# A change to a kernel

A Trainium2 kernel in Tile for eight cores. Each change is traced through the code before it is run; then its result is given, and at the end why.

## The inputs

From the reference program:

~~~python
kernel_name = 'mk_vit_tower_d1_tok_img1024_r4_9f3988'
~~~

The reference program's inputs, by name, type and shape, before any split over the cores:

~~~text
x: bfloat16 [4, 512, 256, 4]
L0_tok_weight: bfloat16 [256, 4]
L0_tok_weighted_sum: bfloat16 [256, 256]
L0_attn_W_qkv: bfloat16 [256, 768]
L0_attn_b_qkv: bfloat16 [768]
L0_attn_W_proj: bfloat16 [256, 256]
L0_attn_b_proj: bfloat16 [256]
L0_ffn_Wr: bfloat16 [256, 8]
L0_ffn_br: bfloat16 [8]
L0_ffn_W1: bfloat16 [8, 256, 1024]
L0_ffn_b1: bfloat16 [8, 1024]
L0_ffn_W2: bfloat16 [8, 1024, 256]
L0_ffn_b2: bfloat16 [8, 256]
~~~

## The kernel

This version passes the check below. Parts that the changes do not touch are left out, as marked.

~~~python
import contextlib
import numpy as np
import ml_dtypes
from concourse import mybir
import concourse.bass as bass
from concourse.kernels.custom_comms import mesh
from concourse.libnrt import PhysicalAddress, get_dma_mask_from_physical, logical_to_physical_core_id
F = mybir.dt.float32
B = mybir.dt.bfloat16
I32 = mybir.dt.int32
AF = mybir.ActivationFunctionType
OP = mybir.AluOpType
AX = mybir.AxisListType
GROUPS = [list(range(8))]
BF = ml_dtypes.bfloat16
def input_shard_spec():
    return {"x": (("core_a", "core_b"), None, None, None)}
def _slopes():
    s = np.array([2.0 ** (-0.5 * (i + 1)) for i in range(16)], np.float32)
    return s.astype(BF).astype(np.float32)
def _constants():
    sl = _slopes()
# ... lines 23 to 48 left out
def kernel(tc, ins, outs):
# ... lines 50 to 55 left out
    pmask_d = nc.inline_tensor(pmask_np, name="c_pmask")
    xin = ins["x"][:, :, :, :].rearrange("b t i d -> (b t) (i d)")
    with (
        tc.tile_pool(name="sb", bufs=1) as sb,
        tc.tile_pool(name="wk", bufs=2) as wk,
        nc.allow_non_contiguous_dma(reason="small bias vectors"),
        contextlib.ExitStack() as phase,
    ):
        pbig = phase.enter_context(tc.tile_pool(name="pbig", bufs=2, space=bass.MemoryType.PSUM))
        psm = phase.enter_context(tc.tile_pool(name="psm", bufs=2, space=bass.MemoryType.PSUM))
        pacc = phase.enter_context(tc.tile_pool(name="pacc", bufs=2, space=bass.MemoryType.PSUM))
        def big(shape, dt=F):
            return pbig.tile(shape, dt, name="big", tag="big")
        def sm(shape, dt=F):
            return psm.tile(shape, dt, name="sm", tag="sm")
        def acc(shape, dt=F):
            return pacc.tile(shape, dt, name="acc", tag="acc")
        ET = mybir.EngineType
        pid = nc.sync.partition_id()
        half = pid % 2
        identt = sb.tile([128, 128], B, name="identt")
        wsb = sb.tile([128, 2, 256], B, name="wsb")
        wsm = sb.tile([128, 2, 4], B, name="wsm")
        xs = [sb.tile([128, 2, 1024], B, name=f"x{hf}") for hf in range(2)]
        wqkv = sb.tile([128, 2, 768], B, name="wqkv")
        qc = sb.tile([128, 4, 256], B, name="qc")
        kc = sb.tile([128, 4, 512], B, name="kc")
        decay = sb.tile([128, 16, 128], B, name="decay")
        misc = sb.tile([128, 640], B, name="misc")
        bv = sb.tile([128, 2], B, name="bv")
        wproj = sb.tile([128, 2, 256], B, name="wproj")
        bproj = sb.tile([1, 256], B, name="bproj")
        bpc = sb.tile([128, 2], B, name="bpc")
        br = sb.tile([128, 8], B, name="br")
        wr = sb.tile([128, 2, 8], B, name="wr")
        pmask = sb.tile([128, 8], F, name="pmask")
        b1p = sb.tile([128, 1024], B, name="b1p")
        b1T = sb.tile([128, 8, 8], F, name="b1T")
        b2p = sb.tile([128, 256], B, name="b2p")
        w1 = [sb.tile([128, 2, 1024], B, name=f"w1_{e}") for e in range(8)]
        w2 = [sb.tile([128, 8, 256], B, name=f"w2_{e}") for e in range(8)]
        bqkv = ins["L0_attn_b_qkv"]
        junk = sb.tile([128, 512], B, name="junk")
        brow = sb.tile([1, 2, 16, 32], B, name="brow")
        quarter = sb.tile([1, 2], B, name="quarter")
        nc.vector.memset(junk[:], 0.0)
        nc.vector.memset(brow[:], 0.0)
        nc.vector.memset(quarter[:, 0:1], 0.25)
        nc.vector.memset(quarter[:, 1:2], 1.0)
        oT = sb.tile([128, 2, 768], B, name="oT")
        SW = sb.tile([128, 2, 768], B, name="SW")
        nc.vector.memset(b1p[:], 0.0)
        nc.vector.memset(b2p[:], 0.0)
        va = sb.tile([128, 4, 16, 32], B, name="va")
        nc.vector.memset(va[:, :, :, 17:32], 0.0)
        every = [sb.tile([128, 8, 256], B, name=f"every{t}") for t in range(2)]
        wqk = sb.tile([128, 2, 2, 16, 32], B, name="wqk")
        nc.gpsimd.memset(wqk[:], 0.0)
        with tc.manual_schedule(engines={ET.SP}):
            nc.scalar.dma_start(out=identt[:], in_=misc_d[:, 0:128])
            nc.scalar.dma_start(out=wsb[:], in_=ins["L0_tok_weighted_sum"][:, :].rearrange("(b p) i -> p b i", p=128))
            nc.scalar.dma_start(out=wsm[:], in_=ins["L0_tok_weight"][:, :].rearrange("(b p) d -> p b d", p=128))
            nc.sync.dma_start(out=xs[0][:], in_=xin[bass.ds(half * 256, 256), :].rearrange("(t p) f -> p t f", p=128))
            nc.sync.dma_start(out=xs[1][:], in_=xin[bass.ds((1 - half) * 256, 256), :].rearrange("(t p) f -> p t f", p=128))
            nc.scalar.dma_start(out=wqkv[:], in_=ins["L0_attn_W_qkv"][:, :].rearrange("(b p) f -> p b f", p=128))
            nc.sync.dma_start(out=qc[:], in_=qc_d[bass.ds(half, 1), :, :, :].rearrange("o p t q -> p (o t) q"))
            nc.scalar.dma_start(out=brow[:, :, :, 0:16], in_=bqkv[0:512].rearrange("(o w h d) -> o w h d", o=1, w=2, d=16))
            nc.sync.dma_start(out=kc[:], in_=kc_d[:, :, :])
            nc.sync.dma_start(out=bv[:], in_=bqkv[512:768].rearrange("(b p) -> p b", p=128))
            nc.sync.dma_start(out=decay[:], in_=se_d[:, :, :])
            nc.sync.dma_start(out=misc[:, 128:640], in_=misc_d[:, 128:640])
            nc.sync.dma_start(out=wproj[:], in_=ins["L0_attn_W_proj"][:, :].rearrange("(b p) f -> p b f", p=128))
            nc.sync.dma_start(out=bproj[:], in_=ins["L0_attn_b_proj"][:].rearrange("(o c) -> o c", o=1))
            nc.sync.dma_start(out=bpc[:], in_=ins["L0_attn_b_proj"][:].rearrange("(b p) -> p b", p=128))
            nc.sync.dma_start(out=br[:], in_=ins["L0_ffn_br"][:].partition_broadcast(128))
            nc.sync.dma_start(out=wr[:], in_=ins["L0_ffn_Wr"][:, :].rearrange("(b p) e -> p b e", p=128))
            nc.sync.dma_start(out=pmask[:], in_=pmask_d[bass.ds(pid, 1), :, :].rearrange("o p r -> (o p) r"))
            nc.sync.dma_start(out=b1p[0:8, :], in_=ins["L0_ffn_b1"][:, :])
            nc.sync.dma_start(out=b2p[0:8, :], in_=ins["L0_ffn_b2"][:, :])
            for e in range(8):
                nc.sync.dma_start(out=w1[e][:], in_=ins["L0_ffn_W1"][e, :, :].rearrange("(k p) h -> p k h", p=128))
                nc.sync.dma_start(out=w2[e][:], in_=ins["L0_ffn_W2"][e, :, :].rearrange("(k p) h -> p k h", p=128))
        ident = identt[:]
        upper = misc[:, 256:384]
        iota1 = misc[:, 384:640]
        dg = sb.tile([128, 2, 4, 128], B, name="dg")
        wsmf = sb.tile([128, 2, 4], F, name="wsmf")
        wt_hi = sb.tile([128, 2, 4, 256], B, name="wt_hi")
        mhalf = sb.tile([128, 2], F, name="mhalf")
        bqkf = sb.tile([128, 2, 4], F, name="bqkf")
        hnT = sb.tile([128, 2, 512], B, name="hnT")
        hres = sb.tile([128, 2, 256], F, name="hres")
        qa = sb.tile([128, 4, 256], B, name="qa")
        ka = sb.tile([128, 4, 512], B, name="ka")
        wflat = wqk[:].rearrange("p c w h d -> p c w (h d)")
        wbb = sb.tile([128, 2, 128], B, name="wbb")
        ones = sb.tile([128, 128], B, name="ones")
        avg = sb.tile([128, 128], B, name="avg")
        wrc = sb.tile([128, 2, 8], F, name="wrc")
        wrs = sb.tile([128, 2, 2, 8], B, name="wrs")
        wpT = sb.tile([128, 2, 256], B, name="wpT")
        wpr = sb.tile([128, 2, 8], F, name="wpr")
        wprs = sb.tile([128, 2, 2, 8], B, name="wprs")
        wts_ = sb.tile([128, 2, 2, 4, 8], B, name="wts_")
        wtr = sb.tile([128, 2, 4, 8], F, name="wtr")
        wtrs = sb.tile([128, 2, 2, 4, 8], B, name="wtrs")
        lres = sb.tile([128, 2, 8], F, name="lres")
        def token_weights(ib, ob, ps):
            nc.tensor.matmul(ps, wsb[:, ob, ib * 128:(ib + 1) * 128], dg[:, ob], start=True, stop=True)
            return wt_hi[:, ib, :, ob * 128:(ob + 1) * 128]
        xT = {}
        def turn_x(hf, t, copy):
            xp = (sm if hf == 0 else acc)([128, 8, 128], B)
            for ib in range(2):
                for d in range(4):
                    src = xs[hf][:, t, :].rearrange("p (b i d) -> p b i d", b=2, d=4)[:, ib, :, d]
                    nc.tensor.transpose(xp[:, ib * 4 + d, :], src, ident)
            xT[hf, t] = sb.tile([128, 8, 128], B, name=f"xT{hf}{t}")
            copy(xT[hf, t][:], xp[:])
        hps, hns, pads = {}, {}, {}
        stat = {}
        def tokens(hf, t, pool, c0=0, c1=8):
            if c0 == 0:
                if hf == 1:
                    pads[t] = pool([128, 512])
                    hps[hf, t] = pads[t][:, 0:256]
                else:
                    hps[hf, t] = pool([128, 256])
            hp = hps[hf, t]
            for c in range(c0, c1):
                nc.tensor.matmul(hp[:], xT[hf, t][:, c, :], wt_hi[:, c // 4, c % 4, :], start=(c == 0), stop=(c == 7), skip_group_check=True)
        def moments(hf, t):
            hp = hps[hf, t]
            st = wk.tile([128, 6], F, name="st")
            mv = wk.tile([128, 2], F, name="mv")
            rstd = wk.tile([128, 1], F, name="rstd")
            nc.vector.bn_stats(st[:], hp[:])
            nc.vector.bn_aggr(mv[:], st[:])
            nc.vector.tensor_scalar(rstd[:], mv[:, 1:2], 1e-5, None, op0=OP.add)
            nc.gpsimd.tensor_tensor(rstd[:], rstd[:], mhalf[:, 0:1], op=OP.pow)
            stat[hf, t] = mv, rstd
        def moments1():
            st = wk.tile([128, 2, 6], F, name="st1")
            mv = wk.tile([128, 2, 2], F, name="mv1")
            rstd = wk.tile([128, 2], F, name="rstd1")
# ... lines 201 to 211 left out
        def normal(hf, t, act=False):
            hp, (mv, rstd) = hps[hf, t], stat[hf, t]
            hn = wk.tile([128, 256], B, name="hn")
            if act:
                nb = wk.tile([128, 1], F, name="nb")
                nc.vector.scalar_tensor_tensor(nb[:], mv[:, 0:1], -1.0, rstd[:], op0=OP.mult, op1=OP.mult)
                nc.scalar.activation(hn[:], hp[:], AF.Identity, bias=nb[:], scale=rstd[:])
            else:
                nc.vector.tensor_scalar(hn[:], hp[:], mv[:, 0:1], rstd[:], op0=OP.subtract, op1=OP.mult)
            hns[hf, t] = hn
        tps = {}
        def turn_h(hf, t, out=True):
            tps[hf, t] = tp = (big if hf == 0 else sm)([128, 2, 128], B)
            for cb in range(2):
                nc.tensor.transpose(tp[:, cb, :], hns[hf, t][:, cb * 128:(cb + 1) * 128], ident)
            if out:
                evacuate_h(hf, t)
        def evacuate_h(hf, t):
            c0 = hf * 256 + t * 128
            nc.vector.tensor_copy(hnT[:, :, c0:c0 + 128], tps[hf, t][:])
        def queries(t, pool=sm):
            ps = pool([128, 256])
            for cb in range(2):
                nc.tensor.matmul(ps[:], wflat[:, cb, 0, t * 128:(t + 1) * 128], hnT[:, cb, 0:256], start=(cb == 0), stop=(cb == 1))
            nc.vector.scalar_tensor_tensor(qa[:, t, :], ps[:], bqkf[:, 0, t:t + 1], qc[:, t, :], op0=OP.add, op1=OP.add)
        def keys(hf, t, pool=sm, act=False):
            ps = pool([128, 256])
            cs = slice(hf * 256, hf * 256 + 256)
            if act:
                nc.tensor.matmul(ps[:], ident, kc[:, t, cs], start=True, stop=False)
            for cb in range(2):
                nc.tensor.matmul(ps[:], wflat[:, cb, 1, t * 128:(t + 1) * 128], hnT[:, cb, cs], start=(cb == 0 and not act), stop=(cb == 1))
            if act:
                nc.scalar.activation(ka[:, t, cs], ps[:], AF.Identity, bias=bqkf[:, 1, t:t + 1])
                return
            nc.vector.scalar_tensor_tensor(ka[:, t, cs], ps[:], bqkf[:, 1, t:t + 1], kc[:, t, cs], op0=OP.add, op1=OP.add)
        def values(hf, copy):
            ps = sm([128, 2, 256])
            for t in range(2):
                for cb in range(2):
                    c0 = hf * 256 + t * 128
                    nc.tensor.matmul(ps[:, t, :], hnT[:, cb, c0:c0 + 128], wqkv[:, cb, 512:768], start=(cb == 0), stop=(cb == 1))
            copy(va[:, hf * 2:hf * 2 + 2, :, 0:16], ps[:].rearrange("p t (h d) -> p t h d", d=16))
        pv, pw = [], []
        pts = {}
        def router_weights():
            tp = sm([128, 2, 256], B)
            for a in range(2):
                for b in range(2):
                    nc.tensor.transpose(tp[:, b, a * 128:(a + 1) * 128], wproj[:, a, b * 128:(b + 1) * 128], ident)
            nc.vector.tensor_copy(wpT[:], tp[:])
        def expert_bias():
            for hb in range(8):
                nc.tensor.matmul(pads[1][:, 256 + hb * 8:264 + hb * 8], b1p[0:8, hb * 128:(hb + 1) * 128], identt[0:8, 0:8], start=False, stop=True, skip_group_check=True)
            for cb in range(2):
                nc.tensor.matmul(pads[1][:, 320:328], avg[:], wr[:, cb, :], start=False, stop=(cb == 1), skip_group_check=True)
        def output_bias():
            for cb in range(2):
                nc.tensor.matmul(pads[0][:, 256:512], bv[:, cb:cb + 1].to_broadcast([128, 128]), wproj[:, cb, :], start=False, stop=False, skip_group_check=True)
            nc.tensor.matmul(pads[0][:, 256:512], ones[0:1, :], bproj[:], start=False, stop=True, skip_group_check=True)
        def evacuate_bias():
            nc.vector.tensor_copy(obias[:], pads[0][:, 256:512])
            nc.vector.tensor_copy(b1T[:].rearrange("p h e -> p (h e)"), pads[1][:, 256:320])
            for cb in range(2):
                nc.vector.tensor_tensor(wrc[:, cb, :], wr[:, cb, :], pads[1][:, 320:328], op=OP.subtract)
            nc.vector.tensor_copy(wrs[:, :, 0, :], wrc[:])
            nc.vector.tensor_tensor(wrs[:, :, 1, :], wrc[:], wrs[:, :, 0, :], op=OP.subtract)
        def residual_fold():
            wt = wk.tile([128, 2, 4, 8], F, name="wt")
            nc.vector.tensor_tensor(wt[:], wsm[:].unsqueeze(3).to_broadcast([128, 2, 4, 8]), wrc[:].unsqueeze(2).to_broadcast([128, 2, 4, 8]), op=OP.mult)
            nc.vector.tensor_copy(wts_[:, :, 0], wt[:])
            nc.vector.tensor_tensor(wts_[:, :, 1], wt[:], wts_[:, :, 0], op=OP.subtract)
# ... lines 284 to 302 left out
        def residual_logits(q):
# ... lines 304 to 306 left out
            for c in range(8):
                for i in range(2):
                    nc.tensor.matmul(ps[:, q, :], xT[0, q][:, c, :], wtrs[:, i, c // 4, c % 4, :], start=(c == 0 and i == 0), stop=False)
            for i in range(2):
                for cb in range(2):
                    nc.tensor.matmul(ps[:, q, :], bv[:, cb:cb + 1].to_broadcast([128, 128]), wprs[:, cb, i, :], start=False, stop=False)
                    nc.tensor.matmul(ps[:, q, :], bpc[:, cb:cb + 1].to_broadcast([128, 128]), wrs[:, cb, i, :], start=False, stop=(i == 1 and cb == 1))
            if q == 1:
                nc.vector.tensor_copy(lres[:], ps[:])
        def stay1(n, t=None):
            for i in range(n):
                nc.tensor.matmul(pads[i % 2 if t is None else t][:, 256:512], junk[:, 0:128], junk[:, 0:256], start=False, stop=False, skip_group_check=True)
        def scores(hf, pair):
            t, g = pair // 2, (pair % 2) * 2
            pt = sb.tile([128, 2, 2, 256], B, name=f"pt{hf}{pair}", tag="pt", bufs=12)
            ps = big([128, 2, 2, 256])
            for k in range(2):
                for a in range(2):
                    r = 32 * (g + a)
                    nc.tensor.matmul(ps[:, a, k, :], ka[r:r + 32, t, (hf * 2 + k) * 128:(hf * 2 + k + 1) * 128], qa[r:r + 32, t, :], start=True, stop=True, tile_position=(r, 0))
            nc.scalar.activation(pt[:], ps[:], AF.Exp)
            pts[hf, pair] = pt
        def fade(pair):
                pt = pts[0, pair]
                dgl = pt[:].rearrange("p a k (s q) -> p a (k s) q", q=128)[:, :, 0::3, :]
                nc.gpsimd.tensor_tensor(dgl, dgl, decay[:, pair * 2:pair * 2 + 2, :].unsqueeze(2).to_broadcast([128, 2, 2, 128]), op=OP.mult)
        def weighted(hf, pair):
            pt = pts[hf, pair]
            for a in range(2):
                h = pair * 2 + a
                for q in range(2):
                    for k in range(2):
                        if len(pv) < 2:
                            for i in range(2):
                                pw.append(acc([128, 512]))
                                pv.append(pw[-1][:].rearrange("p (q h d) -> p q h d", q=2, d=32))
                        nc.tensor.matmul(pv[h // 8][:, q, h % 8, :], pt[:, a, k, q * 128:(q + 1) * 128], va[:, hf * 2 + k, h, :], start=(hf == 0 and h % 8 == 0 and q == 0 and k == 0), stop=(hf == 1 and k == 1), skip_group_check=True)
        h2 = sb.tile([128, 2, 256], F, name="h2")
        xnb = sb.tile([128, 2, 256], B, name="xnb")
        st2 = sb.tile([128, 2, 6], F, name="st2")
        mv2 = sb.tile([128, 2, 2], F, name="mv2")
        rstd2 = sb.tile([128, 2], F, name="rstd2")
        lg = sb.tile([128, 2, 8], F, name="lg")
        lgc = sb.tile([128, 2, 8], F, name="lgc")
        rs = sb.tile([128, 2, 16], F, name="rs")
        y = sb.tile([128, 2, 256], B, name="y")
        yT = [sb.tile([128, 2, 128], B, name=f"yT{cb}") for cb in range(2)]
        obias = sb.tile([128, 256], F, name="obias")
        hhi = sb.tile([128, 2, 256], B, name="hhi")
        hlo = sb.tile([128, 2, 256], B, name="hlo")
        nmean = sb.tile([128, 2], F, name="nmean")
        nbias = sb.tile([128, 2], F, name="nbias")
        okm = sb.tile([128, 32], F, name="okm")
        okc = sb.tile([128, 1], F, name="okc")
        okb = sb.tile([128, 1], B, name="okb")
        bad = sb.tile([1, 4], I32, name="bad")
        lp = pp = okp = None
        def split_residual():
            nc.gpsimd.tensor_tensor(hres[:], hres[:], obias[:].unsqueeze(1).to_broadcast([128, 2, 256]), op=OP.add)
            nc.gpsimd.tensor_copy(hhi[:], hres[:])
            nc.gpsimd.tensor_tensor(hlo[:], hres[:], hhi[:], op=OP.subtract)
        def normalise(cb):
            r = rs[:, :, cb * 8:cb * 8 + 8]
            nc.vector.reciprocal(r, pv[cb][:, :, :, 16])
            nc.vector.tensor_tensor(y[:, :, cb * 128:(cb + 1) * 128].rearrange("p q (h d) -> p q h d", d=16), pv[cb][:, :, :, 0:16], r.unsqueeze(3).to_broadcast([128, 2, 8, 16]), op=OP.mult)
        def turn_y(cb, copy):
            tp = big([128, 2, 128], B)
            for q in range(2):
                nc.tensor.transpose(tp[:, q, :], y[:, q, cb * 128:(cb + 1) * 128], ident)
            copy(yT[cb][:], tp[:])
        def carry():
            for q in range(2):
                for i, part in enumerate((hhi, hlo)):
                    nc.tensor.matmul(pp[:, q, :], ident, part[:, q, :], start=(q == 0 and i == 0), stop=False, skip_group_check=True)
        def project(cb):
            for q in range(2):
                nc.tensor.matmul(pp[:, q, :], yT[cb][:, q, :], wproj[:, cb, :], start=False, stop=(cb == 1), skip_group_check=True)
            for q in range(2):
                for i in range(2):
                    nc.tensor.matmul(lp[:, q, :], yT[cb][:, q, :], wprs[:, cb, i, :], start=(cb == 0 and q == 0 and i == 0), stop=(cb == 1 and i == 1), skip_group_check=True)
        def check():
            yield nc.vector.tensor_scalar(okm[:], rs[:].rearrange("p q h -> p (q h)"), 1e-15, None, op0=OP.is_ge)
            yield nc.vector.scalar_tensor_tensor(okm[:], rs[:].rearrange("p q h -> p (q h)"), 1e15, okm[:], op0=OP.is_le, op1=OP.mult, accum_out=okc[:])
            yield nc.vector.tensor_copy(okb[:], okc[:])
            nc.tensor.matmul(okp, ones[:], okb[:], start=False, stop=True, skip_group_check=True)
            yield nc.vector.tensor_scalar(bad[:, 0:1], lp[0:1, 2, 0:1], 4095.5, None, op0=OP.is_lt)
# ... lines 393 to 406 left out
        def spin(n, pool=big):
            wu = pool([128, 512])
            for i in range(n):
                nc.tensor.matmul(wu[:, 0:128], junk[:, 0:128], junk[:, 0:128], start=True, stop=True)
        def halves(out, in_):
            nc.scalar.copy(out[:, 0:4, :], in_[:, 0:4, :])
            nc.vector.tensor_copy(out[:, 4:8, :], in_[:, 4:8, :])
        with tc.manual_schedule(engines={ET.PE, ET.DVE, ET.Activation, ET.Pool}):
# ... lines 415 to 418 left out
            for i in range(8):
                nc.tensor.matmul(wu[:], junk[:, 0:128], junk[:], start=True, stop=True)
            nc.gpsimd.memset(mhalf[:], -0.5)
            nc.vector.tensor_copy(wsmf[:], wsm[:])
            for ob in range(2):
                for d in range(4):
                    if ob == 1 and d >= 2:
                        nc.gpsimd.tensor_scalar(dg[:, ob, d, :], ident, wsmf[:, ob, d:d + 1], 0.0, op0=OP.mult, op1=OP.add)
                    else:
                        nc.vector.tensor_scalar(dg[:, ob, d, :], ident, wsmf[:, ob, d:d + 1], None, op0=OP.mult)
            for ob in range(2):
                for ib in range(2):
                    ps = (big, acc)[ob]([128, 512])
                    hi = token_weights(ib, ob, ps[:])
                    (nc.scalar.copy if ib == 0 else nc.vector.tensor_copy)(hi, ps[:])
                turn_x(0, ob, halves)
            spin(6)
            nc.gpsimd.memset(va[:, :, :, 16:17], 1.0)
            for cb in range(2):
                nc.gpsimd.tensor_scalar(wqk[:, cb, 0, :, 0:16], wqkv[:, cb, 0:256].rearrange("p (h d) -> p h d", d=16), 0.25, 0.0, op0=OP.mult, op1=OP.add)
                nc.gpsimd.tensor_copy(wqk[:, cb, 1, :, 0:16], wqkv[:, cb, 256:512].rearrange("p (h d) -> p h d", d=16))
            nc.gpsimd.memset(ones[:], 1.0)
            nc.gpsimd.memset(oT[:], 0.0)
            tokens(0, 0, sm)
            moments(0, 0)
# ... lines 444 to 447 left out
            for w_ in range(2):
                for t in range(4):
                    nc.tensor.matmul(bp[:, w_, t:t + 1], brow[:, w_, t * 4:(t + 1) * 4, :], quarter[:, w_:w_ + 1], start=True, stop=True)
            nc.scalar.copy(bqkf[:], bp[:])
            turn_x(1, 1, nc.scalar.copy)
            normal(0, 0)
            normal(0, 1)
            for t in range(2):
                nc.scalar.copy(hres[:, t, :], hps[0, t][:])
            nc.gpsimd.memset(avg[:], 1.0 / 256.0)
            nc.gpsimd.memset(wbb[:], 0.0)
            for t in range(2):
                nc.gpsimd.memset(every[t][:], 0.0)
            turn_h(0, 0)
            tokens(1, 0, acc, 0, 3)
            turn_h(0, 1)
            tokens(1, 0, acc, 3, 6)
            queries(0)
            keys(0, 0, act=True)
            queries(1, big)
            tokens(1, 0, acc, 6, 8)
# ... lines 469 to 492 left out
            stay1(2, 1)
            normal(1, 1, True)
            normal(1, 0)
            fade(3)
# ... lines 497 to 561 left out
        def exact_attention():
            tri = sb.tile([128, 4, 128], F, name="tri", tag="ptf", bufs=1)
            for hh in range(4):
                nc.vector.tensor_scalar(tri[:, hh, :], misc[:, 128:256], 2.0 ** (-0.5 * (hh + 1)), None, op0=OP.mult)
            qt = sb.tile([128, 256], B, name="qt", tag="pt", bufs=12)
            kt = sb.tile([128, 512], B, name="kt", tag="pt", bufs=12)
            with tc.For_i(0, 4, 1) as t:
                nc.vector.tensor_copy(qt[:], qa[:, bass.ds(t, 1), :].rearrange("p o q -> p (o q)"))
                nc.vector.tensor_copy(kt[:], ka[:, bass.ds(t, 1), :].rearrange("p o k -> p (o k)"))
                for hh in range(4):
                    r = 32 * hh
                    for q in range(2):
# ... lines 574 to 577 left out
                        mx = wk.tile([128, 1], F, name="mx")
                        nc.vector.reduce_max(mx[:], ps[:], axis=AX.X)
                        nc.vector.tensor_scalar(mx[:], mx[:], -1.0, None, op0=OP.mult)
                        pe = sb.tile([128, 512], B, name="pe", tag="pt", bufs=12)
# ... lines 582 to 585 left out
                        pq = sb.tile([128, 4, 128], B, name="pq", tag="pt", bufs=12)
# ... lines 587 to 600 left out
        top = sb.tile([128, 2, 8], F, name="top")
        ntop = sb.tile([128, 2], F, name="ntop")
        ex = sb.tile([128, 2, 8], F, name="ex")
        sel = sb.tile([128, 2, 8], B, name="sel")
        wts = sb.tile([128, 2, 8], F, name="wts")
        wsum = sb.tile([128, 2], F, name="wsum")
        rank1 = sb.tile([128, 2, 8], F, name="rank1")
        cnt = sb.tile([128, 8], F, name="cnt")
        cnti = sb.tile([1, 8], I32, name="cnti")
        offi = sb.tile([1, 8], I32, name="offi")
        scan = sb.tile([1, 8], F, name="scan")
        zero8 = sb.tile([1, 8], F, name="zero8")
        nc.gpsimd.memset(zero8[:], 0.0)
        warm = sb.tile([1, 1], F, name="warm")
        with tc.manual_schedule(engines={ET.PE, ET.DVE, ET.Activation}):
            nc.vector.tensor_tensor(nbias[:], nmean[:], rstd2[:], op=OP.mult)
            nc.scalar.activation(xnb[:, 0, :], h2[:, 0, :], AF.Identity, bias=nbias[:, 0:1], scale=rstd2[:, 0:1])
            nc.vector.tensor_tensor(lg[:], lgc[:], rstd2[:].unsqueeze(2).to_broadcast([128, 2, 8]), op=OP.mult)
            nc.vector.tensor_tensor(lg[:], lg[:], br[:].unsqueeze(1).to_broadcast([128, 2, 8]), op=OP.add)
            for q in range(2):
                nc.vector.max(top[:, q, :], lg[:, q, :])
            nc.vector.tensor_tensor(sel[:], lg[:], top[:, :, 1:2].to_broadcast([128, 2, 8]), op=OP.is_ge)
            spin(12)
            rk = sm([128, 3, 8])
            nc.tensor.matmul(rk[:, 2, :], ones[:], sel[:, 0, :], start=True, stop=False)
            nc.tensor.matmul(rk[:, 2, :], ones[:], sel[:, 1, :], start=False, stop=True)
            nc.tensor.matmul(rk[:, 0, :], upper, sel[:, 0, :], start=True, stop=True)
            nc.tensor.matmul(rk[:, 1, :], ones[:], sel[:, 0, :], start=True, stop=False)
            nc.tensor.matmul(rk[:, 1, :], upper, sel[:, 1, :], start=False, stop=True)
            spin(6)
            nc.vector.tensor_scalar(ntop[:], top[:, :, 0], -1.0, None, op0=OP.mult)
            nc.vector.tensor_scalar(xnb[:, 1, :], h2[:, 1, :], mv2[:, 1, 0:1], rstd2[:, 1:2], op0=OP.subtract, op1=OP.mult)
            for q in range(2):
                nc.scalar.activation(ex[:, q, :], lg[:, q, :], AF.Exp, bias=ntop[:, q:q + 1])
            nc.scalar.activation(warm[:], ex[0:1, 1, 0:1], AF.Gelu)
            nc.vector.tensor_scalar(cnti[:], rk[0:1, 2, :], 1.0, None, op0=OP.max)
            nc.vector.tensor_copy(cnt[:], rk[:, 2, :])
            nc.vector.scalar_tensor_tensor(rank1[:], rk[:, 0:2, :], 1.0, sel[:], op0=OP.add, op1=OP.mult)
        cnt_all = sb.tile([128, 8, 8], F, name="cnt_all")
        mesh.tile_mesh_allgather_device(tc, cnt_all[:], cnt[:], "R p f -> S p R f", replica_groups=GROUPS)
        phase.close()
        pm = phase.enter_context(tc.tile_pool(name="pm", bufs=1, space=bass.MemoryType.PSUM, reuse_waits="tile"))
        pn = [nc.tensor.shape_register(e) for e in range(16)]
        an = [nc.scalar.shape_register(e) for e in range(16)]
        dn = [nc.vector.shape_register(e) for e in range(8)]
        vals = {}
        def load_counts(et):
            _, vals[et] = nc.values_load_multi_w_load_instructions(cnti[0:1, :], engines=[et], min_val=1, max_val=256, skip_runtime_bounds_check_because="counts of 256 tokens, raised to at least 1")
        def set_shapes(eng, regs, et, e0, step):
            v = vals[et][e0 % 8:e0 % 8 + 4]
            if et in consts:
                one = consts[et][0]
                inner = one if step or e0 < 8 else 0
                rows = (consts[et][2], consts[et][1]) if step else (one, one)
                eng.move_shape(regs[e0:e0 + 4], [[(inner, n), rows, (one, one), (one, one)] for n in v])
                return
            eng.move_shape(regs[e0:e0 + 4], [[(1, n), (step, 2)] if step else [(int(e0 < 8), n)] for n in v])
        def offsets():
            yield nc.vector.tensor_tensor_scan(scan[:], cnt[0:1, :], zero8[:], 0.0, op0=OP.add, op1=OP.add)
            yield nc.vector.tensor_tensor(scan[:], scan[:], cnt[0:1, :], op=OP.subtract)
            yield nc.vector.tensor_scalar(offi[:], scan[:], 512.0, None, op0=OP.min)
        offs = {}
        def load_offsets(et):
            _, offs[et] = nc.values_load_multi_w_load_instructions(offi[0:1, :], engines=[et], min_val=0, max_val=512, skip_runtime_bounds_check_because="lowered to at most 512")
        wb = sb.tile([128, 2, 128], F, name="wb")
        S = sb.tile([128, 8, 2, 256], B, name="S")
        ST = sb.tile([128, 8, 128], B, name="ST")
        SW7 = sb.tile([128, 2, 256], B, name="SW7")
        WT = sb.tile([128, 2, 128], B, name="WT")
        ST7 = sb.tile([128, 4, 128], B, name="ST7")
        osb7 = sb.tile([128, 2, 256], B, name="osb7")
        osb = sb.tile([128, 4, 256], B, name="osb")
        ots = [sb.tile([128, 2, 256], B, name=f"ots{i}") for i in range(2)]
        for i in range(2):
            nc.gpsimd.memset(ots[i][:], 0.0)
        xgs = [sb.tile([128, 2, 256], B, name=f"xgs{i}") for i in range(2)]
        gT = [xs[i][:].rearrange("p t (h c) -> p (t h) c", c=256) for i in range(2)]
        def select(e):
            for t in range(2):
                nc.vector.tensor_scalar(S[:, e, t, :], iota1, rank1[:, t, e:e + 1], None, op0=OP.is_equal)
        def weigh(e, eng, et):
            for t in range(2):
                if e == 7:
                    eng.tensor_scalar(SW7[:, t, :], S[:, e, t, :], wb[:, t, e:e + 1], 0.0, op0=OP.mult, op1=OP.add)
                elif eng is nc.gpsimd:
                    eng.tensor_scalar(SW[:, t, bass.ds(offs[et][e], 256)], S[:, e, t, :], wb[:, t, e:e + 1], 0.0, op0=OP.mult, op1=OP.add)
                else:
                    eng.tensor_scalar(SW[:, t, bass.ds(offs[et][e], 256)], S[:, e, t, :], wb[:, t, e:e + 1], None, op0=OP.mult)
        tmp = sb.tile([128, 8, 8], F, name="tmp")
        base = sb.tile([128, 8], F, name="base")
        gr = sb.tile([128, 2, 8], F, name="gr")
        def gates():
            for q in range(2):
                yield nc.vector.scalar_tensor_tensor(wts[:, q, :], ex[:, q, :], 1.0, sel[:, q, :], op0=OP.mult, op1=OP.mult, accum_out=wsum[:, q:q + 1])
            yield nc.vector.reciprocal(wsum[:], wsum[:])
            yield nc.vector.tensor_tensor(wts[:], wts[:], wsum[:].unsqueeze(2).to_broadcast([128, 2, 8]), op=OP.mult)
        def keep():
            yield nc.vector.tensor_tensor(tmp[:], cnt_all[:].rearrange("p r e -> p e r"), pmask[:].unsqueeze(1).to_broadcast([128, 8, 8]), op=OP.mult)
            yield nc.vector.reduce_sum(base[:], tmp[:], axis=AX.X)
            yield nc.vector.tensor_tensor(gr[:], rank1[:], base[:].unsqueeze(1).to_broadcast([128, 2, 8]), op=OP.add)
            yield nc.vector.scalar_tensor_tensor(wb[:, :, 0:8], gr[:], 512.0, wts[:], op0=OP.is_le, op1=OP.mult)
        state = {}
        def gather(e):
            xg = pm.tile([128, 2, 256], F, name="xg", tag="xg", bufs=1)
            for cb in range(2):
                for t in range(2):
                    nc.tensor.matmul(xg[:, cb, :].shape_from_register(pn[e]), xnb[:, t, cb * 128:(cb + 1) * 128], S[:, e, t, :].shape_from_register(pn[e]), start=(t == 0), stop=(t == 1))
            nc.vector.tensor_copy(xgs[e % 2][:].shape_from_register(dn[e]), xg[:].shape_from_register(dn[e]))
        def first(e, between=None):
            for u in range(4):
                if u == 2 and between is not None:
                    gather(between)
                hp = pm.tile([128, 2, 256], F, name="hp", tag="hp", bufs=4)
                for k in range(2):
                    hb = u * 2 + k
                    o = hp[:, k, :].shape_from_register(pn[e])
                    if u >= 2:
                        nc.tensor.matmul(o, b1p[:, hb * 128:(hb + 1) * 128], ident[:, e:e + 1].to_broadcast([128, 256]).shape_from_register(pn[8 + e]), start=True, stop=False)
                    for cb in range(2):
                        nc.tensor.matmul(o, w1[e][:, cb, hb * 128:(hb + 1) * 128], xgs[e % 2][:, cb, :].shape_from_register(pn[e]), start=(u < 2 and cb == 0), stop=(cb == 1))
                if u >= 2:
                    nc.scalar.activation(gT[e % 2][:, u * 2:(u + 1) * 2, :].shape_from_register(an[8 + e]), hp[:].shape_from_register(an[8 + e]), AF.Gelu)
                    continue
                for k in range(2):
                    hb = u * 2 + k
                    nc.scalar.activation(gT[e % 2][:, hb, :].shape_from_register(an[e]), hp[:, k, :].shape_from_register(an[e]), AF.Gelu, bias=b1T[:, hb, e:e + 1])
        def second(e):
            op_ = pm.tile([128, 2, 256], F, name="op", tag="op", bufs=2)
            for cb in range(2):
                for hb in range(8):
                    nc.tensor.matmul(op_[:, cb, :].shape_from_register(pn[e]), w2[e][:, hb, cb * 128:(cb + 1) * 128], gT[e % 2][:, hb, :].shape_from_register(pn[e]), start=(hb == 0), stop=(hb == 7))
            nc.vector.tensor_copy(ots[e % 2][:].shape_from_register(dn[e]), op_[:].shape_from_register(dn[e]))
        def place(e):
            nc.vector.tensor_copy(oT[:, :, bass.ds(offs[ET.DVE][e], 256)], ots[e % 2][:])
        with tc.manual_schedule(engines={ET.PE, ET.DVE, ET.Activation, ET.Pool}):
            load_counts(ET.PE)
            set_shapes(nc.tensor, pn, ET.PE, 0, 0)
            set_shapes(nc.tensor, pn, ET.PE, 8, 0)
            load_counts(ET.Activation)
            set_shapes(nc.scalar, an, ET.Activation, 0, 0)
            set_shapes(nc.scalar, an, ET.Activation, 8, 256)
            set_shapes(nc.scalar, an, ET.Activation, 4, 0)
            set_shapes(nc.scalar, an, ET.Activation, 12, 256)
            off_, gate_, keep_ = offsets(), gates(), keep()
            select(0)
            load_counts(ET.DVE)
            set_shapes(nc.vector, dn, ET.DVE, 0, 256)
            gather(0)
            wu = pm.tile([128, 2, 256], F, name="op", tag="op", bufs=2)
            for i in range(8):
                nc.tensor.matmul(wu[:, 0, 0:128], junk[:, 0:128], junk[:, 0:128], start=True, stop=True)
            select(1)
            set_shapes(nc.tensor, pn, ET.PE, 4, 0)
            set_shapes(nc.tensor, pn, ET.PE, 12, 0)
            next(off_)
            next(gate_)
            first(0, 1)
            select(2)
            next(off_)
            next(gate_)
            next(off_)
            next(gate_)
            next(gate_)
            load_offsets(ET.Pool)
            for i in range(1, 9):
                if i < 8:
                    first(i, i + 1 if i < 7 else None)
                if i == 1:
                    set_shapes(nc.vector, dn, ET.DVE, 4, 256)
                if i < 6:
                    select(i + 2)
                if i == 1:
                    load_offsets(ET.DVE)
                    next(keep_)
                    next(keep_)
                    next(keep_)
                    next(keep_)
                    nc.gpsimd.tensor_copy(wbb[:, :, 0:8], wb[:, :, 0:8])
                if 1 <= i < 6:
                    for e in range(0 if i == 1 else i + 2, i + 3):
                        weigh(e, nc.gpsimd, ET.Pool)
                second(i - 1)
                if i < 8:
                    place(i - 1)
                if i == 3:
                    gates_t = pm.tile([128, 2, 128], B, name="fin", tag="fin", bufs=1)
                    for t in range(2):
                        nc.tensor.transpose(gates_t[:, t, :], wbb[:, t, :], ident)
                    nc.vector.tensor_copy(WT[:], gates_t[:])
                if i == 6:
                    b2g = pm.tile([128, 2, 256], F, name="fin", tag="fin", bufs=1)
                    for t in range(2):
                        nc.tensor.matmul(b2g[:, t, :], WT[:, t, :], b2p[:], start=True, stop=True)
                    sp = pm.tile([128, 8, 128], B, name="xg", tag="xg", bufs=1)
                    for j in range(8):
                        nc.tensor.transpose(sp[:, j, :], SW[:, j % 2, (j // 2) * 128:(j // 2 + 1) * 128], ident)
                    nc.vector.tensor_copy(ST[:], sp[:])
                    nc.vector.tensor_tensor(h2[:], b2g[:], h2[:], op=OP.add)
                if i == 7:
                    tp = pm.tile([128, 4, 128], B, name="xg", tag="xg", bufs=1)
                    for j in range(4):
                        nc.tensor.transpose(tp[:, j, :], SW7[:, j % 2, (j // 2) * 128:(j // 2 + 1) * 128], ident)
                    nc.scalar.copy(ST7[:], tp[:])
            def turn(out, copy, src, b0):
                tr = pm.tile([128, 2, 256], B, name="hp", tag="hp", bufs=4)
                for j in range(4):
                    b = b0 + j // 2
                    nc.tensor.transpose(tr[:, j // 2, (j % 2) * 128:(j % 2 + 1) * 128], src[:, j % 2, b * 128:(b + 1) * 128], ident)
                copy(out, tr[:])
            turn(osb[:, 0:2, :], nc.vector.tensor_copy, oT, 0)
            turn(osb[:, 2:4, :], nc.scalar.copy, oT, 2)
            turn(osb7[:], nc.vector.tensor_copy, ots[1], 0)
            res = [sb.tile([128, 256], B, name=f"res{t}") for t in range(2)]
            fin = pm.tile([128, 2, 256], F, name="fin", tag="fin", bufs=1)
            fin1 = pm.tile([128, 2, 256], F, name="xg", tag="xg", bufs=1)
            fins = [fin[:, 0, :], fin1[:, 0, :]]
            def combine(t, b):
                if b < 4:
                    nc.tensor.matmul(fins[t], ST[:, b * 2 + t, :], osb[:, b, :], start=(b == 0), stop=False)
                else:
                    nc.tensor.matmul(fins[t], ST7[:, (b - 4) * 2 + t, :], osb7[:, b - 4, :], start=False, stop=(b == 5))
            combine(0, 0)
            combine(0, 1)
            combine(1, 0)
            for b in range(2, 6):
                combine(0, b)
            nc.vector.tensor_tensor(res[0][:], fins[0], h2[:, 0, :], op=OP.add)
            for b in range(1, 6):
                combine(1, b)
            nc.vector.tensor_tensor(res[1][:], fins[1], h2[:, 1, :], op=OP.add)
        with tc.collective(replica_groups=GROUPS, shared_outs=[e[:] for e in every], sems=2) as cc:
            for arm in tc.SwitchCoreId([ET.Pool]):
                chip = arm.logical - arm.logical % 8
                phys = [logical_to_physical_core_id(chip + r, arm.node_id_4) for r in range(8)]
                rank = arm.logical % 8
                if rank == 0:
                    cc.wait_entry_barrier(synchronizes=[e[:] for e in every])
                    total = sum(get_dma_mask_from_physical(p, phys[0]).bit_count() for p in phys[1:])
                    for t in range(2):
                        cc.wait_inc(cc.sems[t], total, acquire=[every[t][:]])
                else:
                    to = PhysicalAddress.from_phys(phys[0], node_id=arm.node_id_4)
                    for t in range(2):
# ... lines 844 to 848 left out
        for t in range(2):
            nc.sync.dma_start(out=rows[t][:, 0, :], in_=res[t][:])
        for t in range(2):
            (nc.sync, nc.scalar)[t].dma_start(out=rows[t][:, 1:8, :], in_=every[t][:, 1:8, :])
~~~

## The check

Each version is built for the chip and then run in the instruction-level simulator with its race detector on. The run must end, and the outputs must be finite and agree with the reference within bounds. A version can fail by a data race, a semaphore race, a deadlock, NaN or inf, wrong values, a read of memory that it has not written, or a refusal by the build. The simulator fills memory that was never written with NaN and refuses most reads of bytes that still belong to an earlier tile. Tile gives a tile its slot at its first write; tiles of one tag take their slots in the order in which the code first writes them, while other ready work may be reordered; a deadlock over slots is found when the kernel is built.

## Change 1, to the kernel above

~~~diff
--- before.py
+++ after.py
@@ -91,7 +91,8 @@
         pmask = sb.tile([128, 8], F, name="pmask")
         b1p = sb.tile([128, 1024], B, name="b1p")
         b1T = sb.tile([128, 8, 8], F, name="b1T")
-        b2p = sb.tile([128, 256], B, name="b2p")
+        b2p = sb.tile([8, 256], B, name="b2p")
+        b2T = sb.tile([128, 2, 8], F, name="b2T")
         w1 = [sb.tile([128, 2, 1024], B, name=f"w1_{e}") for e in range(8)]
         w2 = [sb.tile([128, 8, 256], B, name=f"w2_{e}") for e in range(8)]
         bqkv = ins["L0_attn_b_qkv"]
@@ -105,7 +106,6 @@
         oT = sb.tile([128, 2, 768], B, name="oT")
         SW = sb.tile([128, 2, 768], B, name="SW")
         nc.vector.memset(b1p[:], 0.0)
-        nc.vector.memset(b2p[:], 0.0)
         va = sb.tile([128, 4, 16, 32], B, name="va")
         nc.vector.memset(va[:, :, :, 17:32], 0.0)
         every = [sb.tile([128, 8, 256], B, name=f"every{t}") for t in range(2)]
@@ -131,7 +131,7 @@
             nc.sync.dma_start(out=wr[:], in_=ins["L0_ffn_Wr"][:, :].rearrange("(b p) e -> p b e", p=128))
             nc.sync.dma_start(out=pmask[:], in_=pmask_d[bass.ds(pid, 1), :, :].rearrange("o p r -> (o p) r"))
             nc.sync.dma_start(out=b1p[0:8, :], in_=ins["L0_ffn_b1"][:, :])
-            nc.sync.dma_start(out=b2p[0:8, :], in_=ins["L0_ffn_b2"][:, :])
+            nc.sync.dma_start(out=b2p[:], in_=ins["L0_ffn_b2"][:, :])
             for e in range(8):
                 nc.sync.dma_start(out=w1[e][:], in_=ins["L0_ffn_W1"][e, :, :].rearrange("(k p) h -> p k h", p=128))
                 nc.sync.dma_start(out=w2[e][:], in_=ins["L0_ffn_W2"][e, :, :].rearrange("(k p) h -> p k h", p=128))
@@ -148,7 +148,6 @@
         qa = sb.tile([128, 4, 256], B, name="qa")
         ka = sb.tile([128, 4, 512], B, name="ka")
         wflat = wqk[:].rearrange("p c w h d -> p c w (h d)")
-        wbb = sb.tile([128, 2, 128], B, name="wbb")
         ones = sb.tile([128, 128], B, name="ones")
         avg = sb.tile([128, 128], B, name="avg")
         wrc = sb.tile([128, 2, 8], F, name="wrc")
@@ -264,6 +263,8 @@
             for hb in range(8):
                 nc.tensor.matmul(pads[1][:, 256 + hb * 8:264 + hb * 8], b1p[0:8, hb * 128:(hb + 1) * 128], identt[0:8, 0:8], start=False, stop=True, skip_group_check=True)
             for cb in range(2):
+                nc.tensor.matmul(pads[1][:, 328 + cb * 8:336 + cb * 8], b2p[:, cb * 128:(cb + 1) * 128], identt[0:8, 0:8], start=False, stop=True, skip_group_check=True)
+            for cb in range(2):
                 nc.tensor.matmul(pads[1][:, 320:328], avg[:], wr[:, cb, :], start=False, stop=(cb == 1), skip_group_check=True)
         def output_bias():
             for cb in range(2):
@@ -272,6 +273,7 @@
         def evacuate_bias():
             nc.vector.tensor_copy(obias[:], pads[0][:, 256:512])
             nc.vector.tensor_copy(b1T[:].rearrange("p h e -> p (h e)"), pads[1][:, 256:320])
+            nc.vector.tensor_copy(b2T[:].rearrange("p b e -> p (b e)"), pads[1][:, 328:344])
             for cb in range(2):
                 nc.vector.tensor_tensor(wrc[:, cb, :], wr[:, cb, :], pads[1][:, 320:328], op=OP.subtract)
             nc.vector.tensor_copy(wrs[:, :, 0, :], wrc[:])
@@ -455,7 +457,6 @@
             for t in range(2):
                 nc.scalar.copy(hres[:, t, :], hps[0, t][:])
             nc.gpsimd.memset(avg[:], 1.0 / 256.0)
-            nc.gpsimd.memset(wbb[:], 0.0)
             for t in range(2):
                 nc.gpsimd.memset(every[t][:], 0.0)
             turn_h(0, 0)
@@ -642,7 +643,7 @@
         pm = phase.enter_context(tc.tile_pool(name="pm", bufs=1, space=bass.MemoryType.PSUM, reuse_waits="tile"))
         pn = [nc.tensor.shape_register(e) for e in range(16)]
         an = [nc.scalar.shape_register(e) for e in range(16)]
-        dn = [nc.vector.shape_register(e) for e in range(8)]
+        dn = [nc.vector.shape_register(e) for e in range(16)]
         vals = {}
         def load_counts(et):
             _, vals[et] = nc.values_load_multi_w_load_instructions(cnti[0:1, :], engines=[et], min_val=1, max_val=256, skip_runtime_bounds_check_because="counts of 256 tokens, raised to at least 1")
@@ -650,7 +651,7 @@
             v = vals[et][e0 % 8:e0 % 8 + 4]
             if et in consts:
                 one = consts[et][0]
-                inner = one if step or e0 < 8 else 0
+                inner = one if et == ET.DVE or e0 < 8 else 0
                 rows = (consts[et][2], consts[et][1]) if step else (one, one)
                 eng.move_shape(regs[e0:e0 + 4], [[(inner, n), rows, (one, one), (one, one)] for n in v])
                 return
@@ -666,7 +667,6 @@
         S = sb.tile([128, 8, 2, 256], B, name="S")
         ST = sb.tile([128, 8, 128], B, name="ST")
         SW7 = sb.tile([128, 2, 256], B, name="SW7")
-        WT = sb.tile([128, 2, 128], B, name="WT")
         ST7 = sb.tile([128, 4, 128], B, name="ST7")
         osb7 = sb.tile([128, 2, 256], B, name="osb7")
         osb = sb.tile([128, 4, 256], B, name="osb")
@@ -699,6 +699,7 @@
             yield nc.vector.reduce_sum(base[:], tmp[:], axis=AX.X)
             yield nc.vector.tensor_tensor(gr[:], rank1[:], base[:].unsqueeze(1).to_broadcast([128, 2, 8]), op=OP.add)
             yield nc.vector.scalar_tensor_tensor(wb[:, :, 0:8], gr[:], 512.0, wts[:], op0=OP.is_le, op1=OP.mult)
+        fin = pm.tile([128, 2, 256], F, name="fin")
         state = {}
         def gather(e):
             xg = pm.tile([128, 2, 256], F, name="xg", tag="xg", bufs=1)
@@ -729,7 +730,8 @@
             for cb in range(2):
                 for hb in range(8):
                     nc.tensor.matmul(op_[:, cb, :].shape_from_register(pn[e]), w2[e][:, hb, cb * 128:(cb + 1) * 128], gT[e % 2][:, hb, :].shape_from_register(pn[e]), start=(hb == 0), stop=(hb == 7))
-            nc.vector.tensor_copy(ots[e % 2][:].shape_from_register(dn[e]), op_[:].shape_from_register(dn[e]))
+            for cb in range(2):
+                nc.vector.tensor_scalar(ots[e % 2][:, cb, :].shape_from_register(dn[8 + e]), op_[:, cb, :].shape_from_register(dn[8 + e]), b2T[:, cb, e:e + 1], None, op0=OP.add)
         def place(e):
             nc.vector.tensor_copy(oT[:, :, bass.ds(offs[ET.DVE][e], 256)], ots[e % 2][:])
         with tc.manual_schedule(engines={ET.PE, ET.DVE, ET.Activation, ET.Pool}):
@@ -755,6 +757,7 @@
             next(off_)
             next(gate_)
             first(0, 1)
+            set_shapes(nc.vector, dn, ET.DVE, 8, 0)
             select(2)
             next(off_)
             next(gate_)
@@ -767,6 +770,7 @@
                     first(i, i + 1 if i < 7 else None)
                 if i == 1:
                     set_shapes(nc.vector, dn, ET.DVE, 4, 256)
+                    set_shapes(nc.vector, dn, ET.DVE, 12, 0)
                 if i < 6:
                     select(i + 2)
                 if i == 1:
@@ -775,27 +779,17 @@
                     next(keep_)
                     next(keep_)
                     next(keep_)
-                    nc.gpsimd.tensor_copy(wbb[:, :, 0:8], wb[:, :, 0:8])
                 if 1 <= i < 6:
                     for e in range(0 if i == 1 else i + 2, i + 3):
                         weigh(e, nc.gpsimd, ET.Pool)
                 second(i - 1)
                 if i < 8:
                     place(i - 1)
-                if i == 3:
-                    gates_t = pm.tile([128, 2, 128], B, name="fin", tag="fin", bufs=1)
-                    for t in range(2):
-                        nc.tensor.transpose(gates_t[:, t, :], wbb[:, t, :], ident)
-                    nc.vector.tensor_copy(WT[:], gates_t[:])
                 if i == 6:
-                    b2g = pm.tile([128, 2, 256], F, name="fin", tag="fin", bufs=1)
-                    for t in range(2):
-                        nc.tensor.matmul(b2g[:, t, :], WT[:, t, :], b2p[:], start=True, stop=True)
                     sp = pm.tile([128, 8, 128], B, name="xg", tag="xg", bufs=1)
                     for j in range(8):
                         nc.tensor.transpose(sp[:, j, :], SW[:, j % 2, (j // 2) * 128:(j // 2 + 1) * 128], ident)
                     nc.vector.tensor_copy(ST[:], sp[:])
-                    nc.vector.tensor_tensor(h2[:], b2g[:], h2[:], op=OP.add)
                 if i == 7:
                     tp = pm.tile([128, 4, 128], B, name="xg", tag="xg", bufs=1)
                     for j in range(4):
@@ -811,7 +805,6 @@
             turn(osb[:, 2:4, :], nc.scalar.copy, oT, 2)
             turn(osb7[:], nc.vector.tensor_copy, ots[1], 0)
             res = [sb.tile([128, 256], B, name=f"res{t}") for t in range(2)]
-            fin = pm.tile([128, 2, 256], F, name="fin", tag="fin", bufs=1)
             fin1 = pm.tile([128, 2, 256], F, name="xg", tag="xg", bufs=1)
             fins = [fin[:, 0, :], fin1[:, 0, :]]
             def combine(t, b):
~~~

### Trace

1. Hunks in order.
 - `b2p` shrinks to [8, 256]; new `b2T` [128, 2, 8] fp32.
 - The zero memset of `b2p` goes; its DMA fills the whole tile.
 - `wbb` goes, with its memset and its copy on Pool.
 - `expert_bias` gains two matmuls into `pads[1]` columns 328:344.
 - `evacuate_bias` copies those columns into `b2T`.
 - `dn` grows from 8 to 16 shape registers.
 - `set_shapes` changes the condition for `inner`.
 - `WT` goes; `fin` is requested earlier, without an explicit tag.
 - `second` evacuates with two `tensor_scalar` adds through `dn[8 + e]`.
 - Two new `set_shapes` calls on DVE, for 8 and 12.
 - The blocks for `gates_t` and `b2g`, and the add into `h2`, go.

2. Arithmetic. Before, `h2` gained `WT.T @ b2p`, the sum over e of wb[t,e]·b2[e]. Now each expert's columns carry out_e + b2[e], and `combine` weights them by `ST`/`ST7`, the transposes of `SW`/`SW7` = S·wb. A token that holds a slot of e gets wb·(out_e + b2_e), and one whose `wb` is masked to 0 gets none of either. The sums are equal apart from bf16 rounding of `ots`, a small term. `h2` was read for `xnb` before the loop, so leaving it unmodified changes only the final add, as intended.

3. Layout of `b2T`. The matmul takes `b2p[:, cb*128:(cb+1)*128]` (K=8, M=128) and `identt[0:8, 0:8]`, so out[p, e] = b2[e, cb*128+p]. cb=0 lands in 328:336 and cb=1 in 336:344. The copy of 328:344 through `p (b e)` gives b2T[p, cb, e]. In `second`, `op_[:, cb, :]` has `w2[e][:, hb, cb*128:...]` stationary, so its partition is channel cb*128+p. The scalar `b2T[:, cb, e:e + 1]` therefore matches.

4. Do the new columns of `pads[1]` hold clean sums? The tile is 512 fp32, one bank. Existing columns are 0:256 tokens, 256:320 b1 and 320:328 avg; 328:344 is touched otherwise only by `stay1`, which multiplies `junk`, memset to 0. The Trainium skill's PSUM page says a matmul without the first flag overwrites where the bit is clear and adds where it is set. If the tokens' `start=(c == 0)` cleared the bank, the new matmuls overwrite; if `stay1` ran between, they add to zero. Neither leaves stale data. The start flag for c==0 comes when the tile is created, ahead of any use of `pads[1]`.

5. Bytes of `b2p`. All 8 partitions by 256 columns are written by `out=b2p[:]`, and the only printed reads are the two matmuls over 8 partitions. The removed memset covered rows 8..127, which no longer exist. `b1p` keeps its memset, since `first` reads all 128 of its partitions. No unwritten read here.

6. Removed names. `wbb`, `WT` and `gates_t` appear in no printed line after the change. Unprinted lines (497 to 561 among them) cannot be checked for `wbb`. The removed Pool copy waited for `wb`; `weigh` on Pool reads `wb` itself, so its own dependency remains. `h2` keeps its reads in the final adds.

7. PSUM space and `fin`. Tags in `pm`: xg 1, hp 4, op 2, fin 1; each slot is 2 KiB, giving 8 banks, exactly PSUM. The tag is `fin`, with the pool's `bufs=1`. The slot is taken at `combine(0, 0)`; no other `fin` tile is left to hold it. `fin1` follows `sp` and `tp` on xg, whose readers (`ST`, `ST7` copies) are issued before it. No slot cycle.

8. Are `dn[8..15]` set before use? `set_shapes(nc.vector, dn, ET.DVE, 8, 0)` comes after `first(0, 1)`, before the loop; the first use is `second(0)` with dn[8] at i=1. `dn[12..15]` are set at i=1; dn[12] is used in `second(4)` at i=5, and dn[15] in `second(7)` at i=8. The slice `vals[et][e0 % 8:...]` gives 0:4 for 8 and 4:8 for 12, the right counts. `gather` still uses dn[0..7] with step 256, set as before.

9. What stride do the new registers get? Two branches exist. Where DVE is in `consts`, `inner` is `one` through `et == ET.DVE`, rows are (one, one), and n columns of one half are walked: correct. Where it is not, `[(int(e0 < 8), n)]` gives stride 0 for e0=8. The definition of `consts` is left out.

10. Same line, other engines. PE with e0=8: inner 0, the wanted broadcast of `ident[:, e:e + 1]`, as before. Activation with e0=8, step 256: formerly `one` through `step`; now, if Activation were in `consts`, it would be 0, and the `Gelu` for u=2,3 would walk a single column of each half. If Activation is not in `consts`, the fallback `[(1, n), (step, 2)]` is untouched.

11. Can membership be narrowed? The `else 0` arm implies PE is in `consts`; the `rows` pair implies an engine with a step is too. The fallback is live only if one of the three callers is absent. With {PE, DVE}, the new condition is exactly "everything but PE's broadcast", and dropping `step` is harmless, because step then implies DVE. That is the consistent reading, but no printed line proves it, so this remains a hidden risk with outcome F.

12. Legality of the new `tensor_scalar`. One PSUM tensor input, a [128,1] fp32 pointer scalar in SBUF, bf16 output to SBUF. The VectorE page of the Trainium skill permits a [P,1] operand read per partition, and PSUM as a source is allowed. The two cb trips write disjoint halves of `ots`; columns beyond n are stale or zero, and the zero columns of S cancel them, or the next `place` overwrites them. `place` reads `ots` on the same engine after both halves, with Tile's own dependency. Sixteen shape registers already serve PE and Activation; the limit for DVE is not stated in the Trainium skill.

13. `evacuate_bias`: the extra DVE copy sits beside existing reads of `pads[1]`, so the release of the acc slot merely includes one more reader before `pw` reuses it. DVE order is code order there, and no wait points backward.

14. Weighing. Bias layout, PSUM bits, slots and register setup all close on printed lines. The riskiest new access is the `dn[8 + e]` walk, closed by `inner = one if et == ET.DVE or e0 < 8 else 0` provided that `consts` holds DVE and not Activation. The forecast is a pass, with wrong values as the alternative.

Verdict before the run: it passes the check (chance of passing: 71 in 100).

### Result

The version passed the check.

## Why change 1 passed

A near version was refused by the build:

~~~text
ValueError: I-1791 (InstTensorTensor): ins[0], tensor 'fin_1778', is in PSUM, which the Pool engine (nc.gpsimd) cannot read or write, and the compiler refuses it. Issue this instruction on nc.vector or nc.scalar, or give it a tensor in SBUF
~~~

From that version to this one (the hunks that bear on the fault; 12 others are left out):

~~~diff
--- before.py
+++ after.py
@@ -265,4 +264,6 @@
                 nc.tensor.matmul(pads[1][:, 256 + hb * 8:264 + hb * 8], b1p[0:8, hb * 128:(hb + 1) * 128], identt[0:8, 0:8], start=False, stop=True, skip_group_check=True)
             for cb in range(2):
+                nc.tensor.matmul(pads[1][:, 328 + cb * 8:336 + cb * 8], b2p[:, cb * 128:(cb + 1) * 128], identt[0:8, 0:8], start=False, stop=True, skip_group_check=True)
+            for cb in range(2):
                 nc.tensor.matmul(pads[1][:, 320:328], avg[:], wr[:, cb, :], start=False, stop=(cb == 1), skip_group_check=True)
         def output_bias():
@@ -273,4 +274,5 @@
             nc.vector.tensor_copy(obias[:], pads[0][:, 256:512])
             nc.vector.tensor_copy(b1T[:].rearrange("p h e -> p (h e)"), pads[1][:, 256:320])
+            nc.vector.tensor_copy(b2T[:].rearrange("p b e -> p (b e)"), pads[1][:, 328:344])
             for cb in range(2):
                 nc.vector.tensor_tensor(wrc[:, cb, :], wr[:, cb, :], pads[1][:, 320:328], op=OP.subtract)
@@ -651,5 +652,5 @@
             if et in consts:
                 one = consts[et][0]
-                inner = one if step or e0 < 8 else 0
+                inner = one if et == ET.DVE or e0 < 8 else 0
                 rows = (consts[et][2], consts[et][1]) if step else (one, one)
                 eng.move_shape(regs[e0:e0 + 4], [[(inner, n), rows, (one, one), (one, one)] for n in v])
@@ -730,5 +731,6 @@
                 for hb in range(8):
                     nc.tensor.matmul(op_[:, cb, :].shape_from_register(pn[e]), w2[e][:, hb, cb * 128:(cb + 1) * 128], gT[e % 2][:, hb, :].shape_from_register(pn[e]), start=(hb == 0), stop=(hb == 7))
-            nc.vector.tensor_copy(ots[e % 2][:].shape_from_register(dn[e]), op_[:].shape_from_register(dn[e]))
+            for cb in range(2):
+                nc.vector.tensor_scalar(ots[e % 2][:, cb, :].shape_from_register(dn[8 + e]), op_[:, cb, :].shape_from_register(dn[8 + e]), b2T[:, cb, e:e + 1], None, op0=OP.add)
         def place(e):
             nc.vector.tensor_copy(oT[:, :, bass.ds(offs[ET.DVE][e], 256)], ots[e % 2][:])
@@ -783,18 +786,9 @@
                 if i < 8:
                     place(i - 1)
-                if i == 3:
-                    gates_t = pm.tile([128, 2, 128], B, name="fin", tag="fin", bufs=1)
-                    for t in range(2):
-                        nc.tensor.transpose(gates_t[:, t, :], wbb[:, t, :], ident)
-                    nc.vector.tensor_copy(WT[:], gates_t[:])
                 if i == 6:
-                    b2g = pm.tile([128, 2, 256], F, name="fin", tag="fin", bufs=1)
-                    for t in range(2):
-                        nc.tensor.matmul(b2g[:, t, :], WT[:, t, :], b2p[:], start=True, stop=True)
                     sp = pm.tile([128, 8, 128], B, name="xg", tag="xg", bufs=1)
                     for j in range(8):
                         nc.tensor.transpose(sp[:, j, :], SW[:, j % 2, (j // 2) * 128:(j // 2 + 1) * 128], ident)
                     nc.vector.tensor_copy(ST[:], sp[:])
-                    nc.gpsimd.tensor_tensor(h2[:], b2g[:], h2[:], op=OP.add)
                 if i == 7:
                     tp = pm.tile([128, 4, 128], B, name="xg", tag="xg", bufs=1)
~~~

The riskiest place is how b2 now reaches the output. It is added as `op_` leaves PSUM inside `second`, through `nc.vector.tensor_scalar(ots[e % 2][:, cb, :]...`, with `op_` as its single PSUM input and `b2T[:, cb, e:e + 1]` as a [128, 1] SBUF scalar. VectorE may read PSUM. The bias columns also leave PSUM by `nc.vector.tensor_copy(b2T[:]..., pads[1][:, 328:344])`. The index matches: `b2p[:, cb * 128:(cb + 1) * 128]` puts channel cb*128+p on partition p, as `w2[e]` does for `op_`.

The near version kept `b2g`, a `pm` tile with `name="fin"`, and added it by `nc.gpsimd.tensor_tensor(h2[:], b2g[:], h2[:], op=OP.add)`. That is the InstTensorTensor whose ins[0], 'fin_1778', is in PSUM. The rule is that Pool cannot read or write PSUM; the message states it and the Trainium skill's PSUM page agrees. This version removes that add with the `b2g` tile and its matmuls, and no Pool instruction it adds or moves touches PSUM. The kernel before the change was safe because the same add was issued on `nc.vector`.

The other risk is the stride of `dn[8 + e]`. `inner = one if et == ET.DVE or e0 < 8 else 0` keeps it at one if `consts` holds DVE; `consts` is not printed, and the pass makes that likely.

On a chip. No chip run of this version is shown, and a pass in the simulator leaves that open.

The trace in hindsight. Step 12 decided it: one PSUM tensor input on VectorE, which is the legality the near version broke on Pool. Steps 2 and 3 (sum and layout) and 7 (8 banks: 1 + 4 + 2 + 1) recount correctly.

Step 5 is imprecise in one phrase, "The removed memset covered rows 8..127": `nc.vector.memset(b2p[:], 0.0)` covered all 128 rows, 0 to 127; the DMA then rewrote rows 0 to 7. Its conclusion stands.

Steps 9 to 11 rested on `consts`, which is left out. In the simulator the pass settles the doubt: neither the stride-0 walk on DVE nor the single-column Gelu on Activation, left open as a hidden risk, is in the passing version. Steps 6 and 13 leaned on unprinted lines; the pass bears them out. Step 14 overstates with "all close on printed lines": the register setup rests on `consts`, which is left out, and the calls of `expert_bias` and `evacuate_bias` are not printed.

To carry over. When a sum moves between a PSUM tile and an elementwise instruction, check which engine issues that instruction: a `nc.gpsimd` operand in PSUM is refused, while `nc.vector` may take one. When a new shape register is added, check the stride its setter gives it.
